# A change to a kernel

A Trainium2 kernel in raw Bass. Each change is traced through the code before it is run; then its result is given, and at the end why.

## The inputs

The reference program's inputs, by name, type and shape:

~~~text
dense_ctx: float32 [512, 16]
ids: int32 [512, 32]
tbl_0: float32 [1000, 16]
tbl_1: float32 [1250, 16]
tbl_2: float32 [1000, 16]
tbl_3: float32 [125000, 16]
tbl_4: float32 [1000, 16]
tbl_5: float32 [1000, 16]
tbl_6: float32 [125000, 16]
tbl_7: float32 [12500, 16]
tbl_8: float32 [1250, 16]
tbl_9: float32 [1000, 16]
tbl_10: float32 [12500, 16]
tbl_11: float32 [125000, 16]
tbl_12: float32 [1000, 16]
tbl_13: float32 [12500, 16]
tbl_14: float32 [12500, 16]
tbl_15: float32 [12500, 16]
tbl_16: float32 [12500, 16]
tbl_17: float32 [1250, 16]
tbl_18: float32 [1000, 16]
tbl_19: float32 [1250, 16]
tbl_20: float32 [1000, 16]
tbl_21: float32 [1250, 16]
tbl_22: float32 [125000, 16]
tbl_23: float32 [1000, 16]
tbl_24: float32 [1000, 16]
tbl_25: float32 [1000, 16]
tbl_26: float32 [1250, 16]
tbl_27: float32 [12500, 16]
tbl_28: float32 [12500, 16]
tbl_29: float32 [12500, 16]
tbl_30: float32 [1250, 16]
tbl_31: float32 [125000, 16]
W_top1: float32 [272, 512]
b_top1: float32 [512]
W_top2: float32 [512, 256]
b_top2: float32 [256]
W_top3: float32 [256, 1]
L0_rec_W0: float32 [128, 1024]
L0_rec_b0: float32 [128]
L0_rec_W1: float32 [128, 2048]
L0_rec_b1: float32 [128]
L0_rec_W2: float32 [128, 2048]
L0_rec_b2: float32 [128]
~~~

## The kernel

This version passes the check below. Lines that stand in the diff are not repeated here, as marked.

~~~python
# ... lines 1 to 4 stand in the diff
FIELDS, EMBED, BATCH = 32, 16, 512
HALF = 64
ROWS = 32
CHUNKS = BATCH // ROWS
N = ROWS * EMBED
GATHERS = FIELDS * ROWS // P
GROUP = 4
TILES = FIELDS * HALF // P
GROUPS = TILES // GROUP
# ... lines 14 to 21 stand in the diff
F32R = mybir.dt.float32r
I32 = mybir.dt.int32
U32 = mybir.dt.uint32
# ... lines 25 to 53 stand in the diff
    return tiles.rearrange("p t o -> p (t o)")
def dlrm_tower(nc, idx_in, row0_in, ident_in, signs_in, columns_in, table, dense, w_cin, w_top1, w_top2, out):
    with ExitStack() as ctx:
        def sb(name, shape, dt=F32):
            return ctx.enter_context(nc.sbuf_tensor(name, shape, dt))
        def psum(name):
            return ctx.enter_context(nc.psum_tensor(name, [P, N], F32))
        def sem(name):
            return ctx.enter_context(nc.semaphore(name))
        x_dram = nc.dram_tensor("x_scratch", (2, 2 * FIELDS, N), F32, kind="Internal").ap()
        idx = sb("idx", [P, CHUNKS * GATHERS], I32)
        row0 = sb("row0", [P, CHUNKS * GATHERS], I32)
        rows_all = sb("rows_all", [P, CHUNKS * GATHERS], I32)
        rows_now = sb("rows_now", [P, 2, GATHERS], I32)
        ident = sb("ident", [P, P])
        signs = sb("signs", [P, 2])
        gathered = sb("gathered", [P, 2, GATHERS, EMBED])
        x_t = sb("x_t", [P, P])
        x_pair = sb("x_pair", [P, 2, TILES, N])
        x_rep = sb("x_rep", [P, N])
        x_rot = sb("x_rot", [P, GROUP, N])
        x_half = sb("x_half", [P, N])
        z = sb("z", [P, Z_SLOTS, GROUP, N])
        z_high = sb("z_high", [P, PAIR_SLOTS, 2, N], F32R)
        z_low = sb("z_low", [P, PAIR_SLOTS, 2, N], F32R)
        zl_full = sb("zl_full", [P, N])
        zl_high = sb("zl_high", [P, N], F32R)
        zl_parts = sb("zl_parts", [P, N], F32R)
        w_sym = sb("w_sym", [P, GROUP + 1, FIELDS, GROUP])
        w_direct = sb("w_direct", [P, TILES, P])
        w_high = sb("w_high", [P, GROUP + TILES, P], F32R)
        w_low = sb("w_low", [P, GROUP + TILES, P], F32R)
        wl_high = sb("wl_high", [P, P], F32R)
        wl_parts = sb("wl_parts", [P, P], F32R)
        columns = sb("columns", [P, 11])
        bias, bt1, bt2, wt3 = columns[:, 0:3], columns[:, 3:7], columns[:, 7:9], columns[:, 9:11]
        kept01 = sb("kept01", [P, 2, N])
        kept2 = sb("kept2", [P, N])
        sum01 = sb("sum01", [P, BATCH])
        sum2 = sb("sum2", [P, BATCH])
        dense_rows = sb("dense_rows", [P, BATCH // P, EMBED])
        dense_t = sb("dense_t", [EMBED, BATCH])
        wt1 = sb("wt1", [P, 2, 512])
        wt1_dense = sb("wt1_dense", [EMBED, 512])
        wt2 = sb("wt2", [P, 4, 256])
        result = sb("result", [1, BATCH])
        hid1 = x_pair[:, 0, 0:4, :]
        hid2 = x_pair[:, 0, 4:6, :]
        w_raw = [x_pair[:, 1, 4 * i:4 * i + 4, :].rearrange("p t n -> p (t n)") for i in range(4)]
        w0_wide = w_raw[2].rearrange("p (f g) -> p f g", f=FIELDS)
        w0_tall = w_raw[3].rearrange("p (f g) -> p f g", g=FIELDS)
        acc0, acc1, acc2 = psum("acc0"), psum("acc1"), psum("acc2")
        h1 = psum("h1")
        h2 = [psum("h2_even"), psum("h2_odd")]
        x_bank = psum("x_bank")
        spare = psum("spare")
        w_bank = [spare, h2[1]]
        top_bank = [h1, h2[0], x_bank, spare]
        idx_here, w0_here, w1_here, w2_here = sem("idx_here"), sem("w0_here"), sem("w1_here"), sem("w2_here")
        ident_here, small_here, top_here = sem("ident_here"), sem("small_here"), sem("top_here")
        wide_made = sem("wide_made")
        rows_made, rows_copied = sem("rows_made"), sem("rows_copied")
        sym_made, w_turned, w_rounded, w_ready = sem("sym_made"), sem("w_turned"), sem("w_rounded"), sem("w_ready")
        w_copied = sem("w_copied")
        dense_here, dense_turned, dense_ready = sem("dense_here"), sem("dense_turned"), sem("dense_ready")
        gather_done = [sem("gather_even"), sem("gather_odd")]
        x_turned, x_copied, x_stored, x0_here = sem("x_turned"), sem("x_copied"), sem("x_stored"), sem("x0_here")
        xp_here = [[sem(f"xp_here_{b}_{k}") for k in range(GROUPS)] for b in range(2)]
# ... lines 122 to 128 stand in the diff
        top1_done, hid1_ready = sem("top1_done"), sem("hid1_ready")
        top2_done, hid2_ready, top3_done = sem("top2_done"), sem("hid2_ready"), sem("top3_done")
        result_ready, out_stored = sem("result_ready"), sem("out_stored")
        def at(first, per_iteration, turn):
            return first if turn is None else first + turn * (2 * per_iteration)
        def all_iterations(eng, iteration):
            for c in range(FIRST):
                iteration(c, None)
            with eng.Fori(0, TURNS) as turn:
                iteration(FIRST, turn)
                iteration(FIRST + 1, turn)
            for c in range(FIRST + 2 * TURNS, CHUNKS + 1):
                iteration(c, None)
        block = ctx.enter_context(nc.Block())
        @block.sync
        def _(sp):
            sp.dma_start(idx[:], idx_in).then_inc(idx_here, 16)
            sp.dma_start(row0[:], row0_in).then_inc(idx_here, 16)
            w0 = w_cin[0].rearrange("o (f g) -> o f g", g=FIELDS)
            for half in range(2):
                sp.dma_start(w0_tall[:, half * FIELDS:(half + 1) * FIELDS, :], w0).then_inc(w0_here, 16)
            sp.dma_start(w_raw[0], w_cin[1]).then_inc(w1_here, 16)
            sp.dma_start(w_raw[1], w_cin[2]).then_inc(w2_here, 16)
            def store_x(c, turn):
                sp.wait_ge(x_copied, at(c + 1, 1, turn))
                for half in range(2):
                    rows = x_dram[c % 2, half * FIELDS:(half + 1) * FIELDS, :]
                    sp.dma_start(rows.rearrange("(q j) (e b) -> (j e) q b", j=GATHERS, b=ROWS),
                                 x_t[:].rearrange("p (q b) -> p q b", b=ROWS)).then_inc(x_stored, 16)
            def load_x0(c, turn):
                sp.wait_ge(x_stored, at(32 * (c + 1), 32, turn))
                x = x_dram[c % 2]
                wide = [FIELDS, GROUP, N]
                sp.dma_start(x_rep[:], x[0:FIELDS].unsqueeze(1).to_broadcast(wide)).then_inc(x0_here, 16)
                for j in range(GROUP):
                    rotated = bass.AP(x.tensor, x.offset + GROUP * j * N, [[N, FIELDS], [N, GROUP], [1, N]])
                    sp.dma_start(x_rot[:, j, :], rotated).then_inc(x0_here, 16)
                sp.dma_start(x_half[:], x[ROT:ROT + FIELDS].unsqueeze(1).to_broadcast(wide)).then_inc(x0_here, 16)
            def load_pair(c, k):
                src = x_dram[c % 2, 2 * GROUP * k:2 * GROUP * (k + 1), :].rearrange("(t a) n -> a t n", a=2)
                for a in range(2):
                    sp.dma_start(x_pair[HALF * a:HALF * (a + 1), c % 2, GROUP * k:GROUP * (k + 1), :],
                                 src[a:a + 1].to_broadcast([HALF, GROUP, N])).then_inc(xp_here[c % 2][k], 16)
            store_x(0, None)
            load_x0(0, None)
            for k in range(GROUPS):
                load_pair(0, k)
            store_x(1, None)
            load_x0(1, None)
            sp.wait_ge(w_turned, W_LOTS)
# ... lines 179 to 185 stand in the diff
                    if k == 2 and c + 2 < CHUNKS:
                        load_x0(c + 2, turn)
                    if c and c + 1 < CHUNKS:
                        sp.wait_ge(z_made, at(used[k], STEPS, turn))
                        load_pair(c + 1, k)
            all_iterations(sp, iteration)
            sp.wait_ge(result_ready, 1)
            sp.dma_start(out.rearrange("b o -> o b"), result[:]).then_inc(out_stored, 16)
            sp.wait_ge(out_stored, 16)
        @block.gpsimd
        def _(pool):
            def copy_rows(c, turn):
                first = c * GATHERS if turn is None else turn * (2 * GATHERS) + c * GATHERS
                nc.gpsimd.tensor_copy(rows_now[:, c % 2, :],
                                      rows_all[:, bass.ds(first, GATHERS)]).then_inc(rows_copied, 1)
                pool.wait_ge(rows_copied, at(c + 1, 1, turn))
            def gather(c, j):
                pool.indirect_dma_start(
                    gathered[:, c % 2, j, :], None, table,
                    bass.IndirectOffsetOnAxis(ap=rows_now[:, c % 2, j:j + 1].bitcast(U32), axis=0),
                ).then_inc(gather_done[c % 2], 16)
            pool.wait_ge(rows_made, 1)
            for c in range(3):
                if c == 2:
                    pool.wait_ge(x_turned, 1)
                copy_rows(c, None)
# ... lines 212 to 225 stand in the diff
            all_iterations(pool, iteration)
        @block.vector
        def _(dve):
            dve.wait_ge(idx_here, 32)
            nc.vector.tensor_tensor(rows_all[:], idx[:], row0[:], ALU.add).then_inc(rows_made, 1)
            def diagonals(raw, first, dims):
                return bass.AP(raw.tensor, raw.offset + first, [list(raw.ap[0])] + dims)
            wide, tall = 2 * FIELDS, FIELDS
            nc.vector.memset(w_sym[:, GROUP], 0.0).then_inc(sym_made, 1)
            dve.wait_ge(wide_made, 2)
            nc.vector.tensor_tensor(
                w_sym[:, 0:GROUP],
                diagonals(w0_wide, 0, [[GROUP, GROUP], [wide + 1, FIELDS], [1, GROUP]]),
                diagonals(w0_tall, 0, [[GROUP * tall, GROUP], [tall + 1, FIELDS], [tall, GROUP]]),
                ALU.add).then_inc(sym_made, 1)
            dve.wait_ge(sym_made, 2)
            nc.vector.tensor_copy(w_sym[:, 0, :, 0], diagonals(w0_wide, 0, [[wide + 1, FIELDS]])).then_inc(sym_made, 1)
            nc.vector.tensor_tensor(
                w_sym[:, GROUP, 0:ROT, 0:3],
                diagonals(w0_wide, ROT, [[wide + 1, ROT], [0, 3]]),
                diagonals(w0_tall, ROT * tall, [[tall + 1, ROT], [0, 3]]),
                ALU.add).then_inc(sym_made, 1)
            dve.wait_ge(small_here, 16 * SMALL)
            for u in range(W_LOTS):
                dve.wait_ge(w_rounded, u + 1)
                if u == 1:
                    op = nc.vector.scalar_tensor_tensor(out=wl_parts[:], in0=wl_high[:].bitcast(F32),
                                                        scalar=signs[:, 1:2], in1=w_bank[1][:, 0:P],
                                                        op0=ALU.mult, op1=ALU.add)
                else:
                    first, n, column = split_weights(u)
                    op = nc.vector.tensor_tensor(flat(w_low[:, first:first + n]), w_bank[u % 2][:, column:],
                                                 flat(w_high[:, first:first + n]).bitcast(F32), ALU.subtract)
# ... lines 259 to 312 stand in the diff
            nc.vector.tensor_copy(result[:], acc2[0:1, :]).then_inc(result_ready, 1)
        @block.scalar
        def _(act):
            act.dma_start(ident[:], ident_in).then_inc(ident_here, 16)
            smalls = [(signs[:], signs_in), (columns[:], columns_in)]
            assert len(smalls) == SMALL
            for dst, src in smalls:
                act.dma_start(dst, src).then_inc(small_here, 16)
            act.dma_start(dense_rows[:], dense.rearrange("(t p) e -> p t e", p=P)).then_inc(dense_here, 16)
            act.wait_ge(w0_here, 32)
# ... lines 323 to 329 stand in the diff
                else:
                    first, n, column = split_weights(u)
                    if column:
                        nc.scalar.activation(flat(w_direct[:, 2 * (u - 2):2 * (u - 1)]), w_bank[u % 2][:, 0:column],
# ... lines 334 to 355 stand in the diff
            def layer_out(layer, chunk, pairs, turn):
                act.wait_ge(pairs_used, at(pairs, SPLITS, turn))
                if layer == 2:
                    relu(kept2[:], acc2, 2).then_inc(kept2_out, 1)
                    return
                acc, h, ready, out_sem = ((acc0, h1, h1_ready, kept0_out),
                                          (acc1, h2[chunk % 2], h2_ready, kept1_out))[layer]
                relu(h[0:HALF, :], acc, layer, 1)
# ... lines 364 to 392 stand in the diff
            assert len(tops) == TOPS
            for dst, src in tops:
                act.dma_start(dst, src).then_inc(top_here, 16)
            all_iterations(act, iteration)
            act.wait_ge(sum2_made, CHUNKS - 1)
            layer_out(2, CHUNKS - 1, SPLITS * CHUNKS, None)
            act.wait_ge(top_here, 16 * TOPS)
            for m in range(4):
                act.wait_ge(top1_done, m + 1)
                nc.scalar.activation(hid1[:, m, :], top_bank[m][:], ACT.Relu, bias=bt1[:, m:m + 1]).then_inc(hid1_ready, 1)
            for m in range(2):
                act.wait_ge(top2_done, m + 1)
                nc.scalar.activation(hid2[:, m, :], (acc0, acc1)[m][:], ACT.Relu, bias=bt2[:, m:m + 1]).then_inc(hid2_ready, 1)
        @block.tensor
        def _(pe):
            def turn_x(c, turn):
                pe.wait_ge(gather_done[c % 2], at(16 * GATHERS * (c // 2 + 1), 8 * GATHERS, turn))
                if c:
                    pe.wait_ge(x_copied, at(c, 1, turn))
                nc.tensor.transpose(x_bank[:, 0:P], gathered[:, c % 2].rearrange("p j e -> p (j e)"),
# ... lines 413 to 418 stand in the diff
                    pe.wait_ge(w1_here, 16)
                elif u == 6:
                    pe.wait_ge(w2_here, 16)
                if u >= 2:
                    pe.wait_ge(w_ready, u - 1)
                if u < 2:
                    flat_sym = w_sym[:].rearrange("o j f i -> o (j f i)")
                    tiles = [flat_sym[:, t * P:(t + 1) * P] for t in (range(GROUP) if u == 0 else [GROUP])]
                else:
                    layer, k = divmod(u - 2, GROUPS)
                    tiles = [w_raw[layer][:, t * P:(t + 1) * P] for t in range(GROUP * k, GROUP * (k + 1))]
# ... lines 430 to 479 stand in the diff
                pe.wait_ge(sum01_made, CHUNKS)
                pe.wait_ge(x_copied, CHUNKS)
                for m in range(4):
                    cols = slice(m * P, (m + 1) * P)
# ... lines 484 to 492 stand in the diff
                                 start=False, stop=True).then_inc(top1_done, 1)
            for k in range(4):
                pe.wait_ge(hid1_ready, k + 1)
                for m in range(2):
                    op = nc.tensor.matmul((acc0, acc1)[m][:], wt2[:, k, m * P:(m + 1) * P], hid1[:, k, :],
                                          start=k == 0, stop=k == 3)
                    if k == 3:
                        op.then_inc(top2_done, 1)
            for k in range(2):
                pe.wait_ge(hid2_ready, k + 1)
                op = nc.tensor.matmul(acc2[0:1, :], wt3[:, k:k + 1], hid2[:, k, :], start=k == 0, stop=k == 1)
            op.then_inc(top3_done, 1)
def kernel(**inputs):
    import concourse.bacc as bacc
    import numpy as np
    from concourse.bass_utils import run_bass_kernel_spmd
    tables = [np.asarray(inputs[f"tbl_{f}"]) for f in range(FIELDS)]
    first = np.concatenate([[0], np.cumsum([t.shape[0] for t in tables])[:-1]]).astype(np.int32)
    lay = lambda a: np.ascontiguousarray(
        a.reshape(CHUNKS, ROWS, P // ROWS, GATHERS).transpose(2, 1, 0, 3).reshape(P, CHUNKS * GATHERS))
    signs = np.zeros((P, 2), np.float32)
    signs[1::GROUP, 0] = -1.0
    signs[2::GROUP, 1] = -1.0
    arrays = {
        "idx": lay(np.asarray(inputs["ids"])),
        "row0": lay(np.broadcast_to(first, (BATCH, FIELDS))),
        "ident": np.eye(P, dtype=np.float32),
        "signs": signs,
        "table": np.concatenate(tables, axis=0),
        "dense_ctx": np.asarray(inputs["dense_ctx"]),
    }
    for i in range(3):
        arrays[f"W{i}"] = np.asarray(inputs[f"L0_rec_W{i}"])
    for name in ("W_top1", "W_top2"):
        arrays[name] = np.asarray(inputs[name])
    per_row = [inputs[name] for name in ("L0_rec_b0", "L0_rec_b1", "L0_rec_b2", "b_top1", "b_top2", "W_top3")]
    arrays["columns"] = np.concatenate([np.asarray(a).reshape(-1, P) for a in per_row], axis=0).T
    arrays = {f"in_{name}": np.ascontiguousarray(a) for name, a in arrays.items()}
    nc = bacc.Bacc("TRN2", target_bir_lowering=False, num_devices=1)
    ap = {name[3:]: nc.dram_tensor(name, a.shape, mybir.dt.from_np(a.dtype), kind="ExternalInput").ap()
          for name, a in arrays.items()}
    out = nc.dram_tensor("out", (BATCH, 1), F32, kind="ExternalOutput").ap()
    dlrm_tower(nc, ap["idx"], ap["row0"], ap["ident"], ap["signs"], ap["columns"], ap["table"], ap["dense_ctx"],
               [ap[f"W{i}"] for i in range(3)], ap["W_top1"], ap["W_top2"], out)
    return run_bass_kernel_spmd(nc, [arrays], core_ids=[0]).results[0]["out"]
~~~

## The check

Each version is built for the chip and then run in the instruction-level simulator with its race detector on. The run must end, and the outputs must be finite and agree with the reference within bounds. A version can fail by a data race, a semaphore race, a deadlock, NaN or inf, wrong values, a read of memory that it has not written, or a refusal by the build. The simulator fills memory that was never written with NaN and refuses most reads of bytes that still belong to an earlier tile.

## Change 1, to the kernel above

~~~diff
--- before.py
+++ after.py
@@ -1,4 +1,5 @@
 from contextlib import ExitStack
+from dataclasses import dataclass
 import concourse.bass as bass
 from concourse import mybir
 P = 128
@@ -14,8 +15,12 @@
 ROT = FIELDS // 2
 Z_SLOTS, PAIR_SLOTS = 3, 5
 W_LOTS = 2 + 2 * GROUPS
+X_LOT = 4
 X0_LOADS, SMALL, TOPS = GROUP + 2, 2, 3
-STEPS, SPLITS, POOLED = 2 * GROUPS + 1, 2 * GROUPS + 2, 2 * GROUPS
+DVE_SPLITS = {(2, 3)}
+STEPS, DIRECTS, SPLITS = 2 * GROUPS + 1, 2 * GROUPS, 2 * GROUPS + 2
+DVES = 2 + len(DVE_SPLITS)
+POOLS = SPLITS - DVES
 FIRST = 2
 TURNS = (CHUNKS - 4 - FIRST + 1) // 2
 F32 = mybir.dt.float32
@@ -25,29 +30,38 @@
 ALU = mybir.AluOpType
 ACT = mybir.ActivationFunctionType
 AX = mybir.AxisListType
-assert N == 512 and TILES == 16 and GROUPS == 4 and STEPS % Z_SLOTS == 0 and SPLITS % PAIR_SLOTS == 0
-def steps(c):
-    layers = [1] * (c < CHUNKS) + [0] * (c + 1 < CHUNKS) + [2] * (c >= 1)
-    if c == 0:
-        g, s, p = 1, 2, 0
-    elif c < CHUNKS:
-        g, s, p = STEPS * c - 3, SPLITS * c - 2, POOLED * c - 4
-    else:
-        g, s, p = STEPS * c - 4, SPLITS * c - 4, POOLED * c - 4
-    out = []
-    for layer in layers:
-        for k in range(1 if layer == 0 else GROUPS):
-            out.append((layer, k, g, s, p))
-            g, s, p = g + 1, s + (2 if layer == 0 else 1), p + (layer != 0)
-    return out
-def pairs_through(g):
-    last = STEPS * (CHUNKS - 1) - 3
-    if g < 3:
-        return 2 + g
-    if g < last:
-        c, k = divmod(g + 3, STEPS)
-        return SPLITS * c - 2 + k + 1 + (k >= GROUPS)
-    return SPLITS * (CHUNKS - 1) - 2 + g - last + 1
+assert N == 512 and TILES == 16 and GROUPS == 4 and STEPS % Z_SLOTS == 0 and 2 * SPLITS % PAIR_SLOTS == 0
+@dataclass
+class Step:
+    layer: int
+    chunk: int
+    k: int
+    group: int
+    split: int
+    direct: int
+    pool: int
+    dve: int
+    @property
+    def by_pool(self):
+        return self.layer != 0 and (self.layer, self.k) not in DVE_SPLITS
+    @property
+    def splits(self):
+        return 2 if self.layer == 0 else 1
+def plan():
+    counts, iterations = [1, 2, 0, 0, 2], []
+    for c in range(CHUNKS + 1):
+        layers = [(1, c)] * (c < CHUNKS) + [(0, c + 1)] * (c + 1 < CHUNKS) + [(2, c - 1)] * (c >= 1)
+        iterations.append([])
+        for layer, chunk in layers:
+            for k in range(1 if layer == 0 else GROUPS):
+                step = Step(layer, chunk, k, *counts)
+                iterations[-1].append(step)
+                more = (1, step.splits, layer != 0, step.by_pool, 0 if step.by_pool else step.splits)
+                counts = [a + b for a, b in zip(counts, more)]
+    return iterations
+START = Step(0, 0, 0, 0, 0, 0, 0, 0)
+PLAN = plan()
+BY_GROUP = {step.group: step for steps in PLAN for step in steps} | {0: START}
 def split_weights(u):
     return (0, GROUP, 0) if u == 0 else (GROUP + 2 * (u - 2), 2, 2 * P)
 def flat(tiles):
@@ -122,7 +136,7 @@
         z_made, last_made = sem("z_made"), sem("last_made")
         high_made, last_high = sem("high_made"), sem("last_high")
         low_dve, low_pool, last_parts = sem("low_dve"), sem("low_pool"), sem("last_parts")
-        pairs_used = sem("pairs_used")
+        pairs_used, direct_used = sem("pairs_used"), sem("direct_used")
         h1_ready, h2_ready = sem("h1_ready"), sem("h2_ready")
         kept0_out, kept1_out, kept2_out = sem("kept0_out"), sem("kept1_out"), sem("kept2_out")
         sum01_made, sum2_made = sem("sum01_made"), sem("sum2_made")
@@ -179,7 +193,7 @@
             for k in range(GROUPS):
                 load_pair(1, k)
             def iteration(c, turn):
-                used = {k: g + 1 for layer, k, g, _, _ in steps(c) if layer == 2}
+                used = {step.k: step.group + 1 for step in PLAN[c] if step.layer == 2}
                 if c + 2 < CHUNKS:
                     store_x(c + 2, turn)
                 for k in range(GROUPS):
@@ -212,14 +226,15 @@
                 for j in range(GATHERS):
                     gather(c, j)
             def iteration(c, turn):
-                split = [(g, s) for layer, _, g, s, _ in steps(c) if layer]
+                split = [step for step in PLAN[c] if step.by_pool]
                 if c + 3 < CHUNKS:
                     pool.wait_ge(x_turned, at(c + 2, 1, turn))
                     copy_rows(c + 3, turn)
-                for n, (g, s) in enumerate(split):
-                    pool.wait_ge(high_made, at(s + 1, SPLITS, turn))
-                    nc.gpsimd.tensor_tensor(z_low[:, s % PAIR_SLOTS], z[:, g % Z_SLOTS, 2:4],
-                                            z_high[:, s % PAIR_SLOTS].bitcast(F32), ALU.subtract).then_inc(low_pool, 1)
+                for n, step in enumerate(split):
+                    pool.wait_ge(high_made, at(step.split + 1, SPLITS, turn))
+                    slot = step.split % PAIR_SLOTS
+                    nc.gpsimd.tensor_tensor(z_low[:, slot], z[:, step.group % Z_SLOTS, 2:4],
+                                            z_high[:, slot].bitcast(F32), ALU.subtract).then_inc(low_pool, 1)
                     if c + 3 < CHUNKS:
                         for j in range(n * GATHERS // len(split), (n + 1) * GATHERS // len(split)):
                             gather(c + 3, j)
@@ -259,54 +274,65 @@
                 op.then_inc(w_ready, 1)
             dve.wait_ge(dense_turned, 1)
             nc.vector.tensor_copy(dense_t[:], w_bank[0][0:EMBED, :]).then_inc(dense_ready, 1)
-            def layer0_products(chunk, g, turn):
-                dve.wait_ge(x0_here, at(X0_LOADS * 16 * (chunk + 1), X0_LOADS * 16, turn))
-                nc.vector.tensor_tensor(z[:, g % Z_SLOTS], x_rep[:].unsqueeze(1).to_broadcast([P, GROUP, N]),
+            def free_slot(step, turn):
+                if step.group < Z_SLOTS:
+                    return
+                last = BY_GROUP[step.group - Z_SLOTS]
+                if last.layer:
+                    dve.wait_ge(direct_used, at(last.direct + 1, DIRECTS, turn))
+                if last.by_pool:
+                    dve.wait_ge(low_pool, at(last.pool + 1, POOLS, turn))
+                else:
+                    dve.wait_ge(low_dve, at(last.dve + last.splits, DVES, turn))
+            def products0(step, turn):
+                dve.wait_ge(x0_here, at(X0_LOADS * 16 * (step.chunk + 1), X0_LOADS * 16, turn))
+                nc.vector.tensor_tensor(z[:, step.group % Z_SLOTS], x_rep[:].unsqueeze(1).to_broadcast([P, GROUP, N]),
                                         x_rot[:], ALU.mult).then_inc(z_made, 1)
                 nc.vector.tensor_tensor(zl_full[:], x_rep[:], x_half[:], ALU.mult).then_inc(last_made, 1)
-            def layer0_low(chunk, g, s, turn):
-                for pair in range(2):
-                    dve.wait_ge(high_made, at(s + pair + 1, SPLITS, turn))
-                    nc.vector.tensor_tensor(z_low[:, (s + pair) % PAIR_SLOTS], z[:, g % Z_SLOTS, 2 * pair:2 * pair + 2],
-                                            z_high[:, (s + pair) % PAIR_SLOTS].bitcast(F32),
-                                            ALU.subtract).then_inc(low_dve, 1)
-                dve.wait_ge(last_high, at(chunk + 1, 1, turn))
-                nc.vector.scalar_tensor_tensor(out=zl_parts[:], in0=zl_high[:].bitcast(F32), scalar=signs[:, 0:1],
-                                               in1=zl_full[:], op0=ALU.mult, op1=ALU.add).then_inc(last_parts, 1)
-            def hidden_products(layer, chunk, k, g, turn):
-                if layer == 1:
+            def products(step, turn):
+                chunk, k = step.chunk, step.k
+                if step.layer == 1:
                     dve.wait_ge(xp_here[chunk % 2][k], at(32 * (chunk // 2 + 1), 16, turn))
                 if k == 0:
-                    dve.wait_ge(h1_ready if layer == 1 else h2_ready, at(chunk + 1, 1, turn))
-                h = h1 if layer == 1 else h2[chunk % 2]
-                nc.vector.tensor_tensor(z[:, g % Z_SLOTS], h[:].unsqueeze(1).to_broadcast([P, GROUP, N]),
+                    dve.wait_ge(h1_ready if step.layer == 1 else h2_ready, at(chunk + 1, 1, turn))
+                h = h1 if step.layer == 1 else h2[chunk % 2]
+                nc.vector.tensor_tensor(z[:, step.group % Z_SLOTS], h[:].unsqueeze(1).to_broadcast([P, GROUP, N]),
                                         x_pair[:, chunk % 2, GROUP * k:GROUP * (k + 1), :],
                                         ALU.mult).then_inc(z_made, 1)
+            def low_parts(step, turn):
+                for i in range(step.splits):
+                    s = step.split + i
+                    tiles = slice(2 * i, 2 * i + 2) if step.layer == 0 else slice(2, 4)
+                    dve.wait_ge(high_made, at(s + 1, SPLITS, turn))
+                    nc.vector.tensor_tensor(z_low[:, s % PAIR_SLOTS], z[:, step.group % Z_SLOTS, tiles],
+                                            z_high[:, s % PAIR_SLOTS].bitcast(F32), ALU.subtract).then_inc(low_dve, 1)
+                if step.layer == 0:
+                    dve.wait_ge(last_high, at(step.chunk + 1, 1, turn))
+                    nc.vector.scalar_tensor_tensor(out=zl_parts[:], in0=zl_high[:].bitcast(F32),
+                                                   scalar=signs[:, 0:1], in1=zl_full[:],
+                                                   op0=ALU.mult, op1=ALU.add).then_inc(last_parts, 1)
             def sum_components(chunk, turn, kept, total, ready, made):
                 dve.wait_ge(ready, at(chunk + 1, 1, turn))
                 first = chunk * ROWS if turn is None else turn * (2 * ROWS) + chunk * ROWS
                 nc.vector.tensor_reduce(total[:, bass.ds(first, ROWS)], kept.rearrange("p (e b) -> p b e", b=ROWS),
                                         AX.X, ALU.add).then_inc(made, 1)
             def iteration(c, turn):
-                todo = steps(c)
                 behind = None
-                for n, (layer, k, g, s, _) in enumerate(todo):
-                    if g >= Z_SLOTS:
-                        dve.wait_ge(pairs_used, at(pairs_through(g - Z_SLOTS), SPLITS, turn))
-                    if layer == 0:
-                        layer0_products(c + 1, g, turn)
-                        behind = g, s
-                    else:
-                        hidden_products(layer, c + 1 - layer, k, g, turn)
-                    if behind and (layer or n + 1 == len(todo)):
-                        layer0_low(c + 1, *behind, turn)
-                        behind = None
+                last = len(PLAN[c]) - 1
+                for n, step in enumerate(PLAN[c]):
+                    free_slot(step, turn)
+                    (products if step.layer else products0)(step, turn)
+                    if behind:
+                        low_parts(behind, turn)
+                    behind = None if step.by_pool else step
+                    if n == last and behind:
+                        low_parts(behind, turn)
                     if n == 1 and c >= 1:
                         sum_components(c - 1, turn, kept01[:, (c - 1) % 2], sum01, kept1_out, sum01_made)
-                    if n == min(GROUPS, len(todo) - 1) and c >= 2:
+                    if n == min(5, last) and c >= 2:
                         sum_components(c - 2, turn, kept2[:], sum2, kept2_out, sum2_made)
-            layer0_products(0, 0, None)
-            layer0_low(0, 0, 0, None)
+            products0(START, None)
+            low_parts(START, None)
             all_iterations(dve, iteration)
             sum_components(CHUNKS - 1, None, kept2[:], sum2, kept2_out, sum2_made)
             dve.wait_ge(top3_done, 1)
@@ -323,7 +349,14 @@
             for half in range(2):
                 nc.scalar.activation(w0_wide[:, :, half * FIELDS:(half + 1) * FIELDS], w0_tall[:, 0:FIELDS, :],
                                      ACT.Copy).then_inc(wide_made, 1)
+            def copy_x(c, turn):
+                act.wait_ge(x_turned, at(c + 1, 1, turn))
+                if c:
+                    act.wait_ge(x_stored, at(32 * c, 32, turn))
+                nc.scalar.activation(x_t[:], x_bank[:, 0:P], ACT.Copy).then_inc(x_copied, 1)
             for u in range(W_LOTS):
+                if u == X_LOT:
+                    copy_x(0, None)
                 act.wait_ge(w_turned, u + 1)
                 if u == 1:
                     op = nc.scalar.activation(wl_high[:], w_bank[1][:, 0:P], ACT.Copy)
@@ -334,22 +367,18 @@
                                              ACT.Copy).then_inc(w_copied, 1)
                     op = nc.scalar.activation(flat(w_high[:, first:first + n]), w_bank[u % 2][:, column:], ACT.Copy)
                 op.then_inc(w_rounded, 1)
-            def copy_x(c, turn):
-                act.wait_ge(x_turned, at(c + 1, 1, turn))
-                if c:
-                    act.wait_ge(x_stored, at(32 * c, 32, turn))
-                nc.scalar.activation(x_t[:], x_bank[:, 0:P], ACT.Copy).then_inc(x_copied, 1)
-            def round_pair(g, s, first, turn):
-                act.wait_ge(z_made, at(g + 1, STEPS, turn))
-                if s >= PAIR_SLOTS:
-                    act.wait_ge(pairs_used, at(s - PAIR_SLOTS + 1, SPLITS, turn))
-                nc.scalar.activation(z_high[:, s % PAIR_SLOTS], z[:, g % Z_SLOTS, first:first + 2],
-                                     ACT.Copy).then_inc(high_made, 1)
-            def round_layer0(chunk, g, s, turn):
-                round_pair(g, s, 0, turn)
-                round_pair(g, s + 1, 2, turn)
-                act.wait_ge(last_made, at(chunk + 1, 1, turn))
-                nc.scalar.activation(zl_high[:], zl_full[:], ACT.Copy).then_inc(last_high, 1)
+            def high_parts(step, turn):
+                act.wait_ge(z_made, at(step.group + 1, STEPS, turn))
+                for i in range(step.splits):
+                    s = step.split + i
+                    tiles = slice(2 * i, 2 * i + 2) if step.layer == 0 else slice(2, 4)
+                    if s >= PAIR_SLOTS:
+                        act.wait_ge(pairs_used, at(s - PAIR_SLOTS + 1, SPLITS, turn))
+                    nc.scalar.activation(z_high[:, s % PAIR_SLOTS], z[:, step.group % Z_SLOTS, tiles],
+                                         ACT.Copy).then_inc(high_made, 1)
+                if step.layer == 0:
+                    act.wait_ge(last_made, at(step.chunk + 1, 1, turn))
+                    nc.scalar.activation(zl_high[:], zl_full[:], ACT.Copy).then_inc(last_high, 1)
             def relu(dst, acc, layer, half=None):
                 rows = slice(None) if half is None else slice(HALF * half, HALF * (half + 1))
                 return nc.scalar.activation(dst, acc[rows, :], ACT.Relu, bias=bias[rows, layer:layer + 1])
@@ -364,29 +393,24 @@
                 relu(h[HALF:P, :], acc, layer, 1).then_inc(ready, 1)
                 relu(kept01[HALF * layer:HALF * (layer + 1), chunk % 2], acc, layer, 0).then_inc(out_sem, 1)
             def iteration(c, turn):
-                todo = steps(c)
-                ends = {layer: s + (2 if layer == 0 else 1) for layer, _, _, s, _ in todo}
-                for n, (layer, _, g, s, _) in enumerate(todo):
-                    if n == 2 and c >= 2:
-                        layer_out(2, c - 2, todo[0][3], turn)
-                    if n == 6:
+                ends = {step.layer: step.split + step.splits for step in PLAN[c]}
+                for n, step in enumerate(PLAN[c]):
+                    if n == 3 and c >= 2:
+                        layer_out(2, c - 2, PLAN[c][0].split, turn)
+                    if n == 7:
                         layer_out(1, c, ends[1], turn)
                         if c + 2 < CHUNKS:
                             copy_x(c + 2, turn)
-                    if n == 7 and 0 in ends:
+                    if n == 8:
                         layer_out(0, c + 1, ends[0], turn)
-                    if layer == 0:
-                        round_layer0(c + 1, g, s, turn)
-                    else:
-                        round_pair(g, s, 2, turn)
+                    high_parts(step, turn)
                 if c == 0:
                     layer_out(1, 0, ends[1], None)
                     copy_x(2, None)
                     layer_out(0, 1, ends[0], None)
-            copy_x(0, None)
             act.wait_ge(small_here, 16 * SMALL)
-            round_layer0(0, 0, 0, None)
-            layer_out(0, 0, 2, None)
+            high_parts(START, None)
+            layer_out(0, 0, START.splits, None)
             copy_x(1, None)
             tops = [(wt1[:], w_top1[0:2 * P, :].rearrange("(k p) n -> p k n", p=P)), (wt1_dense[:], w_top1[2 * P:, :]),
                     (wt2[:], w_top2.rearrange("(k p) n -> p k n", p=P))]
@@ -413,6 +437,8 @@
                                     ident[:]).then_inc(x_turned, 1)
             pe.wait_ge(ident_here, 16)
             for u in range(W_LOTS):
+                if u == X_LOT:
+                    turn_x(0, None)
                 if u == 0:
                     pe.wait_ge(sym_made, 4)
                 elif u == 2:
@@ -430,50 +456,55 @@
                 for i, tile in enumerate(tiles):
                     op = nc.tensor.transpose(w_bank[u % 2][:, i * P:(i + 1) * P], tile, ident[:])
                 op.then_inc(w_turned, 1)
-            turn_x(0, None)
             pe.wait_ge(dense_here, 16)
             pe.wait_ge(w_ready, W_LOTS - 1)
             for i in range(BATCH // P):
                 op = nc.tensor.transpose(w_bank[0][0:EMBED, i * P:(i + 1) * P], dense_rows[:, i, :], ident[:])
             op.then_inc(dense_turned, 1)
-            def direct_pair(acc, w, zs, start=False):
+            acc = [acc0, acc1, acc2]
+            def direct_pair(step, turn):
+                if step.k == 0 and step.chunk:
+                    pe.wait_ge(kept1_out if step.layer == 1 else kept2_out, at(step.chunk, 1, turn))
+                pe.wait_ge(z_made, at(step.group + 1, STEPS, turn))
+                lot = GROUPS * (step.layer - 1) + step.k
                 for i in range(2):
-                    nc.tensor.matmul(acc[:], w[:, i], zs[:, i], start=start and i == 0, stop=False)
-            def split_pair(acc, w_tile, s, start=False, stop=False):
-                slot = s % PAIR_SLOTS
-                for part, (w, zs) in enumerate(((w_high, z_high), (w_low, z_high), (w_high, z_low))):
-                    for i in range(2):
-                        op = nc.tensor.matmul(acc[:], w[:, w_tile + i], zs[:, slot, i],
-                                              start=start and part == i == 0, stop=stop and part == 2 and i == 1)
-                op.then_inc(pairs_used, 1)
-            def layer0(chunk, s, turn):
-                if chunk:
-                    pe.wait_ge(kept0_out, at(chunk, 1, turn))
-                for pair in range(2):
-                    pe.wait_ge(low_dve, at(2 * chunk + pair + 1, 2, turn))
-                    if pair == 1:
-                        pe.wait_ge(last_parts, at(chunk + 1, 1, turn))
+                    op = nc.tensor.matmul(acc[step.layer][:], w_direct[:, 2 * lot + i], z[:, step.group % Z_SLOTS, i],
+                                          start=step.k == i == 0, stop=False)
+                op.then_inc(direct_used, 1)
+            def split_pairs(step, turn):
+                if step.layer == 0 and step.chunk:
+                    pe.wait_ge(kept0_out, at(step.chunk, 1, turn))
+                for pair in range(step.splits):
+                    if step.by_pool:
+                        pe.wait_ge(low_pool, at(step.pool + 1, POOLS, turn))
+                    else:
+                        pe.wait_ge(low_dve, at(step.dve + pair + 1, DVES, turn))
+                    if step.layer == 0 and pair == 1:
+                        pe.wait_ge(last_parts, at(step.chunk + 1, 1, turn))
                         nc.tensor.matmul(acc0[:], wl_parts[:], zl_parts[:], start=False, stop=False)
-                    split_pair(acc0, 2 * pair, s + pair, start=pair == 0, stop=pair == 1)
-            def hidden(layer, chunk, k, g, s, p, turn):
-                acc = acc1 if layer == 1 else acc2
-                if k == 0 and chunk:
-                    pe.wait_ge(kept1_out if layer == 1 else kept2_out, at(chunk, 1, turn))
-                lot = GROUPS * (layer - 1) + k
-                pe.wait_ge(z_made, at(g + 1, STEPS, turn))
-                direct_pair(acc, w_direct[:, 2 * lot:2 * lot + 2], z[:, g % Z_SLOTS, 0:2], start=k == 0)
-                pe.wait_ge(low_pool, at(p + 1, POOLED, turn))
-                split_pair(acc, GROUP + 2 * lot, s, stop=k + 1 == GROUPS)
+                    slot = (step.split + pair) % PAIR_SLOTS
+                    tile = 2 * pair if step.layer == 0 else GROUP + 2 * (GROUPS * (step.layer - 1) + step.k)
+                    first = step.layer == pair == 0
+                    last = pair == 1 or step.k + 1 == GROUPS
+                    for part, (w, zs) in enumerate(((w_high, z_high), (w_low, z_high), (w_high, z_low))):
+                        for i in range(2):
+                            op = nc.tensor.matmul(acc[step.layer][:], w[:, tile + i], zs[:, slot, i],
+                                                  start=first and part == i == 0, stop=last and part == 2 and i == 1)
+                    op.then_inc(pairs_used, 1)
             def iteration(c, turn):
-                for n, (layer, k, g, s, p) in enumerate(steps(c)):
-                    if layer == 0:
-                        layer0(c + 1, s, turn)
-                    else:
-                        hidden(layer, c + 1 - layer, k, g, s, p, turn)
+                behind = PLAN[c - 1][-1] if c >= 2 else None
+                for n, step in enumerate(PLAN[c]):
+                    if step.layer:
+                        direct_pair(step, turn)
+                    if behind:
+                        split_pairs(behind, turn)
+                    behind = step
                     if n == 3 and c + 2 < CHUNKS:
                         turn_x(c + 2, turn)
                     if n == 2 and c == CHUNKS:
                         top1_first()
+                if c == 0:
+                    split_pairs(behind, turn)
             def top1_first():
                 pe.wait_ge(top_here, 16 * TOPS)
                 pe.wait_ge(dense_ready, 1)
@@ -484,9 +515,10 @@
                     nc.tensor.matmul(top_bank[m][:], wt1_dense[:, cols], dense_t[:], start=True, stop=False)
                     nc.tensor.matmul(top_bank[m][:], wt1[:, 0, cols], sum01[:], start=False, stop=False)
             pe.wait_ge(w_ready, W_LOTS)
-            layer0(0, 0, None)
+            split_pairs(START, None)
             turn_x(1, None)
             all_iterations(pe, iteration)
+            split_pairs(PLAN[CHUNKS][-1], None)
             pe.wait_ge(sum2_made, CHUNKS)
             for m in range(4):
                 nc.tensor.matmul(top_bank[m][:], wt1[:, 1, m * P:(m + 1) * P], sum2[:],
~~~

### Trace

1. Hunks in order.
- Header: `X_LOT = 4`, `DVE_SPLITS = {(2, 3)}`, `STEPS=9`, `DIRECTS=8`, `SPLITS=10`, `DVES=3`, `POOLS=7`; `steps`/`pairs_through` give way to `PLAN`, `BY_GROUP`, `START`.
- Semaphores: adds `direct_used`.
- SP: `used` from `PLAN`.
- Pool: low parts only for `by_pool` steps.
- DVE: `free_slot` replaces the `pairs_used` wait on z slots; low parts of (2,3) move here; sum of chunk c-2 moves to n=5.
- ACT: `copy_x(0)` at u=4; `layer_out` at n=3, 7, 8.
- PE: `turn_x(0)` at u=4; the split matmuls run one step behind the direct ones; a final flush.

2. Counters. `counts = [1, 2, 0, 0, 2]` after START.
- c=0 has layer 1 k0–3 (groups 1–4, splits 2–5, direct 0–3, pool 0–3) and layer 0 chunk 1 (group 5, splits 6–7, dve 2–3).
- c=1: groups 6–14, splits 8–17, direct 4–11, pool 4–10, dve 4, 5 and 6 for (2,3).
- c=2 starts at 15, 18, 12, 11, 7.
- The increments per iteration are 9, 10, 8, 7, 3, equal to the constants, so `at` adds twice that per turn. The loop covers c=2..11 (TURNS=5).
- Slots repeat: 18 mod 3 = 0, 20 mod 5 = 0. Total splits are 16·10 = 160 = `SPLITS * CHUNKS`.
The numbering is consistent, also for a predecessor taken from PLAN[1] in turn 0, since c=1 already has the regular shape.

3. Can a z slot be overwritten while read? `free_slot` looks at group-3.
- Layers 1 and 2: tiles 0:2 are read by the direct matmuls, closed by `direct_used >= last.direct + 1`; tiles 2:4 by ACT and then by Pool or DVE, closed by `low_pool` or `low_dve`. The low part waits `high_made`, so ACT's read is covered.
- Layer 0: PE reads no z. Group 3 waits `low_dve >= 0 + 2`; group 8 sees group 5 and waits 2+2=4.
Every reader of the slot has a wait.

4. `pairs_used` no longer guards DVE. Is `zl_parts` still safe? In c=0 `low_parts` of chunk 1 runs after `free_slot` of group 5, which waits for group 2's direct matmul (`direct_used` 2). PE issues that after `split_pairs(START)`. In a regular iteration it runs after `free_slot` at n=5, waiting for direct n=2 of the same c, issued after the previous iteration's layer 0 split. The Trainium skill says MATMULs start and complete in program order, so the old read has ended. ACT's read of `zl_full` is closed by DVE's `last_high` wait.

5. z_high/z_low slots. ACT waits `pairs_used >= s-4` before filling slot s%5; Pool and DVE write z_low only after `high_made >= s+1`. The previous PE read of that slot has therefore ended, whichever engine wrote it. `low_pool` is incremented only by Pool, `low_dve` only by DVE, `direct_used` only by PE. No wait has mixed sources.

6. PE order. `direct_pair(n)` comes before `split_pairs(n-1)`.
- c=0 ends with its own flush of layer 0; c=1 starts with `behind=None`.
- c=2 takes `PLAN[1][-1]`, c=16 takes `PLAN[15][-1]`; the final flush takes `PLAN[16][-1]`. Each split runs once.
- `start=step.k == i == 0` opens acc1/acc2 in the first direct matmul; layer 0 opens at pair 0. k3's direct precedes k2's split, and k3's split stops last. Layer 0 stops at pair 1.
- At n=0 acc1 opens while acc2 is still accumulating: different banks, so no bits are cleared across groups.

7. Does the lag create a deadlock? Follow chunk c-2's acc2.
- PE n=0 of c: direct step 0 needs `kept1_out >= c` (ACT n=7 of c-1) and z_made, which needs h1 (ACT n=8 of c-1). Then the split of (2,3) needs `low_dve`.
- DVE flushes that at `n == last`, waiting only for ACT's n=8 rounding, which follows `layer_out(0)`. That waits for layer 0's splits, issued at PE n=5 after direct n=5.
- Direct n=5 needs `kept2_out >= c-1`, from ACT n=3. ACT n=3 waits for splits through c-1, which PE finishes at n=0. DVE's sum at n=5 waits for the same `kept2_out`. No cycle.
- Slots: layer 0's second pair needs split index s-4, which is n=0's split, issued at PE n=1. Split n=8 needs layer 0 pair 0, issued at n=5. Closed.

8. c=0: DVE n=4 is last, so `low_parts` runs at once; ACT has rounded splits 6–7 after `pairs_used` 2 and 3. PE flushes, and `layer_out(0, 1, ends[0])` waits 8. `copy_x(2)` waits x_turned 3, from PE n=3. Closed.

9. Tail. PLAN[15] has 8 steps: n=7 performs `layer_out(1, 15)`, and n=8 is not reached, correctly, since no chunk 16 exists. PLAN[16] has 4 steps: ACT n=3 does `layer_out(2, 14)`; DVE n=3 rounds the low part, then sums chunk 14 (`min(5, 3)`). `top1_first` at n=2 waits `sum01_made >= 16`, produced at DVE n=1. It writes h1, h2[0], x_bank, spare while DVE still reads h2[1]: separate banks. ACT waits `sum2_made >= 15`, then 160 pairs, which the final flush supplies.

10. ACT targets. h1 is rewritten at n=8, after ACT has seen z_made of every layer 1 step. h2[c%2] at n=7 was last read in c-1. kept01 half 0 at n=8 has the parity of chunk c-1, whose sum runs at DVE n=1, before the z_made ACT saw. kept2 at n=3: the prior sum was at n=5 of c-1. All are ordered through z_made.

11. Early `turn_x(0)`. It sits after the `ident_here` wait and waits for the gathers, which need only `rows_made`, DVE's first act. ACT's `copy_x(0)` precedes its lot 4 wait as PE's transpose precedes lot 4: same order, no cycle. x_bank is separate from spare and h2_odd. SP then loads x_pair buffer 0, while raw weights sit in buffer 1; `load_pair(1)` still waits `w_turned` 10.

12. Operands. DVE writing F32R z_low and reading bitcast z_high matches the layer 0 form and is SBUF only. Gathers with seven Pool steps: 7·8//7 = 8, all issued; with four, likewise 8. From c=1 on, `load_x0(c+2)` at k=2 follows the z_made wait for layer 2 k=1, after `products0`.

13. Forecast: no fault stands. The riskiest new access is DVE's overwrite of a z slot while the delayed PE and Pool work is outstanding; `dve.wait_ge(direct_used, ...)` with the low-part wait closes it. The version is expected to pass.

Verdict before the run: it passes the check (chance of passing: 90 in 100).

### Result

The version deadlocked.

~~~text
DeadlockException: Deadlock detected!
simulate(): machine quiescent with 6 timeline(s) still parked — deadlock:
  Core 0: PE waits for ACT, ACT waits for PE.
  The program has branches, so an instruction said to be still to come may never run.
  Core 0: PE is stuck at I-2619 (EventSemaphore, just before kernel.py:471): kept2_out (Sem145) is 14 and must be >= 15. ACT I-1675 (Activation, kernel.py:384) would add 1, but ACT is stuck at it; 1 more instruction would add to it.
  Core 0: ACT is stuck at I-1675 (Activation, kernel.py:384): pairs_used (Sem139) is 155 and must be >= 156. PE I-2628 (Matmult, kernel.py:491) would add 1, but comes 8 instructions after I-2619, where PE is stuck; 4 more instructions would add to it.
  Core 0: DVE is stuck at I-1181 (EventSemaphore, just before kernel.py:299): direct_used (Sem140) is 124 and must be >= 125. PE I-2621 (Matmult, kernel.py:471) would add 1, but comes 2 instructions after I-2619, where PE is stuck; 3 more instructions would add to it.
  Core 0: PL is stuck at I-2713 (EventSemaphore, just after kernel.py:236): barrier_Pool_Activation_PE_DVE_SP_gather (Sem96) is 0 and must be >= 4. ACT I-2704 (Drain, just after kernel.py:429) would add 1, but comes 13 instructions after I-1675, where ACT is stuck; 3 more instructions would add to it.
  Core 0: SP is stuck at I-265 (DMACopy, kernel.py:207): result_ready (Sem153) is 0 and must be >= 1. DVE I-1190 (TensorCopy, kernel.py:339) would add 1, but comes 5 instructions after I-1181, where DVE is stuck.
~~~

## Trying a fix

PE waits at the first chunk 15 layer 2 direct matmul for `kept2_out` 15. ACT, in `layer_out(2, 14)`, waits for `pairs_used` 156, which is `PLAN[16][0].split`; the count is 155. The missing split is chunk 14's (2,3), split 155. In iteration 16 it is `behind`, and the change issues it after `direct_pair`. Every earlier iteration of the lagged code opens with layer 1, so that order is harmless there; `PLAN[16]` opens with layer 2. DVE waits on `direct_used` 125 behind PE; Pool and SP are waiting downstream. The previous acc2 group must close before `direct_pair` asks for its evacuation. PE is the place: moving `layer_out` on ACT cannot supply split 155. No other adjacent steps restart the same layer.

~~~diff
--- before.py
+++ after.py
@@ -495,4 +495,7 @@
                 behind = PLAN[c - 1][-1] if c >= 2 else None
                 for n, step in enumerate(PLAN[c]):
+                    if behind and step.k == 0 and step.layer == behind.layer:
+                        split_pairs(behind, turn)
+                        behind = None
                     if step.layer:
                         direct_pair(step, turn)
~~~

Only iteration 16 changes. The split needs `low_dve` from DVE's flush at the end of iteration 15, so it can run before PE waits. It raises `pairs_used` to 156, ACT releases `kept2_out` 15, and direct 124 then frees DVE. The final flush still brings the total to 160, with each split issued once. The remaining risk is a fault in the top layers, which the first run never reached; their waits look complete, so passing is likely. Chance of passing: 91 in 100.

The patched version passed the check.

The run confirms that issuing chunk 14's last split before chunk 15's first direct pair cures the fault; the patched version was not run on a chip. The test for `step.k == 0` on the layer of `behind` fires in iteration 16 alone, so the lag stays elsewhere. That direct pair reuses acc2, so it has to wait for that split in any case. Placing each carried split ahead of its direct pair throughout iteration 16 would also break the cycle, at the cost of more of the lag.

## Why change 1 failed

The deciding rule, from the code, is that a wait must not precede on its queue the work that satisfies it, even through another engine. In the passing kernel the same kept2 wait was safe, because `hidden` issued its `split_pair` before the next step's wait. A chip would hang too: the Trainium skill's hang page lists unsatisfiable semaphore waits as a cause.

The trace in hindsight. Step 7 went wrong by generality. It ruled out a cycle with "Direct n=5 needs `kept2_out >= c-1`, from ACT n=3", and with "PE finishes at n=0" for the splits that ACT awaits. That holds where layers 1 and 0 come before layer 2. At c=16 layer 2 is already n=0.

Step 6 had recorded the needed fact, "c=16 takes `PLAN[15][-1]`", but checked only that each split runs once. Its remark that at n=0 acc1 opens while acc2 is still accumulating is false at c=16: n=0 there opens acc2, the very bank still awaiting chunk 14's last split. Step 9 visited the tail, yet never ran PE's order from n=0.

Substituting c=16 into `direct_pair` and `layer_out(2, 14)` would have shown each wait needing the other's engine. Step 13's forecast of a pass fell with this.

To carry over. When a change delays one engine's work by a step, run its queue order by hand in a regular iteration and in each one of irregular make-up, the last included. Check that no wait ahead of the work carried over needs that work, directly or through another engine.
